# A change to a kernel

A Trainium2 kernel in raw Bass for eight cores. Each change is traced through the code before it is run; then its result is given, and at the end why.

## The inputs

From the reference program:

~~~python
kernel_name = 'mk_seq_postln_d1_jaxref_r8_9bd5e5'
_drawn_inputs = setup_inputs
def setup_inputs(seed: int=0):
    np.random.seed(seed)
    _w = jnp.asarray
    def _L0_attn_setup():
        import jax, jax.numpy as jnp
        import numpy as np
        B, S, E, H = (2, 256, 128, 16)
        D = E // H
        key = jax.random.key(seed)
        k1, k2, k3 = jax.random.split(key, 3)
        x = jax.random.normal(k1, (B, S, E), dtype=jnp.float32)
        lim_qkv = np.sqrt(6.0 / (E + 3 * E)).astype(np.float32)
        lim_out = np.sqrt(6.0 / (E + E)).astype(np.float32)
        w_qkv = jax.random.uniform(k2, (E, 3 * E), jnp.float32, -lim_qkv, lim_qkv)
        w_out = jax.random.uniform(k3, (E, E), jnp.float32, -lim_out, lim_out)
        return {'x': x, 'w_qkv': w_qkv, 'w_out': w_out}
    _L0_attn_in = _L0_attn_setup()
    def _L0_ffn_setup():
        import jax, jax.numpy as jnp
        import numpy as np
        E, H, I, K = (8, 128, 256, 2)
        B, S = (4, 256)
        key = jax.random.key(seed)
        k1, k2, k3, k4 = jax.random.split(key, 4)
        x = jax.random.normal(k1, (B, S, H), dtype=jnp.float32)
        router_w = jax.random.uniform(k2, (E, H), dtype=jnp.float32, minval=-1.0, maxval=1.0) / np.sqrt(H).astype(np.float32)
        w13 = jax.random.normal(k3, (E, H, 2 * I), dtype=jnp.float32) * 0.02
        w2 = jax.random.normal(k4, (E, I, H), dtype=jnp.float32) * 0.02
        return {'x': x, 'router_w': router_w, 'w13': w13, 'w2': w2}
    _L0_ffn_in = _L0_ffn_setup()
    _d = {'L0_attn_x': _L0_attn_in['x'], 'L0_attn_w_qkv': _L0_attn_in['w_qkv'], 'L0_attn_w_out': _L0_attn_in['w_out'], 'L0_ffn_router_w': _L0_ffn_in['router_w'], 'L0_ffn_w13': _L0_ffn_in['w13'], 'L0_ffn_w2': _L0_ffn_in['w2']}
    _x0 = _d['L0_attn_x']
    _d['L0_attn_x'] = jax.random.normal(jax.random.fold_in(jax.random.key(seed), 1), (4, 1024, 128), dtype=_x0.dtype)
    del _x0
    return _d
def setup_inputs(seed=0):
    import zlib
    import numpy as np
    out = dict(_drawn_inputs(seed))
    spreads = {}
    factors = {'L0_ffn_router_w': 8.0, 'L0_ffn_w13': 8.0, 'L0_ffn_w2': 8.0}
    for name, (base, spread) in spreads.items():
        noise = np.random.default_rng([zlib.crc32(name.encode()), seed]).standard_normal(out[name].shape)
        drawn = base * np.exp(spread * noise) if base else spread * noise
        out[name] = jnp.asarray(drawn.astype(out[name].dtype))
    for name, factor in factors.items():
        out[name] = (out[name] * factor).astype(out[name].dtype)
    return out
~~~

## The kernel

This version passes the check below.

~~~python
from contextlib import ExitStack
import concourse.bass as bass
from concourse import mybir
F32 = mybir.dt.float32
BF16 = mybir.dt.bfloat16
F32R = mybir.dt.float32r
U32 = mybir.dt.uint32
ALU = mybir.AluOpType
ACT = mybir.ActivationFunctionType
AX_X = mybir.AxisListType.X
CORES = 8
P = 128
B, S, E = 4, 1024, 128
H, D = 16, 8
OWN = B * S // CORES
BANK = 512
GROUPS = 2
G = OWN // GROUPS
GT = G // P
KEY_TILES = S // P
PAIRS = H // 2
PGS = GROUPS * PAIRS
QH = 4
QUADS = GROUPS * H // QH
KT = 2
PER_PAIR = KEY_TILES // KT
PER_QUAD = 2 * PER_PAIR
ENTRIES = PGS * PER_PAIR
SCALE = float(D) ** -0.5
EPS = 1e-5
PARTS = 2
Q_PART = [0, 0, 1]
K_PART = [0, 1, 0]
TERMS = len(Q_PART)
STRIDE = TERMS + 1
SLOT = STRIDE * D
SLOTS = P // SLOT
DEPTH = H // SLOTS
ROW_GROUPS = [(0, 1), (1, 2), (2, 4)]
AHEAD = 10
TURN_AFTER = 2
IDLE_FIRST, IDLE_STEP, IDLE_MORE = 32, 6, 3
IDLE_UNTIL = 8
IDLE_COLS = 256
UNITS = 2 * GT
LAG = 2
PBUF = 4
VCOLS = 32
NX, NI = 8, 256
TAKEN = 2
BLOCKS = NI // P
STEPS = GROUPS * NX
DLAG = 4
HBUF = 6
SILUS = 4
SLAG = 2
NORMS = 2 * GROUPS * GT
MINUS_ONES = -1.0058441162109375
def slot_of(pair):
    quad, odd = divmod(pair, 2)
    return 2 * (quad % 2), 2 * (quad // 2) + odd
def head_columns():
    head_at = {}
    for pair in range(PAIRS):
        slot, at = slot_of(pair)
        for head in range(2):
            head_at[slot + head, at] = 2 * pair + head
    return [head_at[slot, at] * D + d for half in range(0, DEPTH, 2) for slot in range(SLOTS) for d in range(D) for at in range(half, half + 2)]
def rows_of_heads():
    return [[float(row // SLOT), float(row % SLOT)] for row in range(P)]
def fill_order():
    fills = []
    for n in range(-AHEAD, ENTRIES):
        if n >= 0:
            fills.append(("scores", n))
        if n + AHEAD < ENTRIES:
            fills.append(("maxima", n + AHEAD))
    return fills
FILLS = fill_order()
FILL_OF = {fill: i for i, fill in enumerate(FILLS)}
BUFFERS = 3
def buffer_of(kind, n):
    return (FILL_OF[kind, n] + BUFFERS - 1) % BUFFERS
def fill_before(kind, n):
    i = FILL_OF[kind, n] - BUFFERS
    return FILLS[i] if i >= 0 else None
def turn_step(pg):
    return (pg + 1) * UNITS - AHEAD + TURN_AFTER
def pair_turned_at(n):
    return [pg for pg in range(PGS) if turn_step(pg) == n]
def need(engine, semaphore, count):
    if count > 0:
        engine.wait_ge(semaphore, count)
def post_ln_block(nc, head_rows, xT, xres, w_qkv, w_out, router_t, w13, w2, out):
    share_scratch = nc.dram_tensor("share_scratch", (GROUPS, NX * GT, P), F32).ap()
    with ExitStack() as ctx:
        def sb(name, shape, dt=F32):
            return ctx.enter_context(nc.sbuf_tensor(name, shape, dt))
        def bank(name, columns=BANK):
            return ctx.enter_context(nc.psum_tensor(name, [P, columns], F32))
        def sem(name):
            return ctx.enter_context(nc.semaphore(name))
        ident = sb("ident", [P, P])
        ident_r = sb("ident_r", [P, P], F32R)
        minus_half = sb("minus_half", [P, NORMS])
        expert = sb("expert", [P, NX])
        wqkv_sb = sb("wqkv_sb", [P, 3 * E])
        wout_sb = sb("wout_sb", [P, E])
        router_sb = sb("router_sb", [P, NX])
        w13_hi = sb("w13_hi", [P, NX, 2 * NI], F32R)
        w13_lo = sb("w13_lo", [P, NX, 2 * NI], F32R)
        w2_sb = sb("w2_sb", [P, NX, BLOCKS, E])
        w13_in = sb("w13_in", [P, WBUF, 2 * NI])
        zero_sb = sb("zero_sb", [P, IDLE_COLS], BF16)
        head_rows_sb = sb("head_rows_sb", [P, 2])
        QX = sb("QX", [P, DEPTH, OWN], F32R)
        KX = sb("KX", [P, DEPTH, S], F32R)
        VX = sb("VX", [P, KEY_TILES, H, VCOLS])
        probs = sb("probs", [P, PBUF, QH, G])
        maxima = sb("maxima", [P, 2, 2, 2, GT])
        row_max = sb("row_max", [P, 2, 2, GT])
        shift_sb = sb("shift_sb", [2 * GT, P], F32R)
        oT_sb = sb("oT_sb", [P, 2, P])
        inv_sum = sb("inv_sum", [P, QH, GT])
        att_sb = sb("att_sb", [P, GROUPS, GT, E])
        attT_sb = sb("attT_sb", [P, G])
        xres_sb = sb("xres_sb", [P, GROUPS, GT, E])
        res_sb = sb("res_sb", [P, GT, E])
        stats = sb("stats", [P, NORMS, 6])
        moment = sb("moment", [P, NORMS, 2])
        var = sb("var", [P, 2, NORMS])
        x1_sb = sb("x1_sb", [P, GT, E])
        x1T_sb = sb("x1T_sb", [P, G])
        x1T_hi = sb("x1T_hi", [P, GROUPS, G], F32R)
        x1T_lo = sb("x1T_lo", [P, GROUPS, G], F32R)
        ranked = sb("ranked", [P, GT, NX])
        ranked_at = sb("ranked_at", [P, GT, NX], U32)
        taken_at = sb("taken_at", [P, GT, TAKEN])
        taken = sb("taken", [P, GT, TAKEN, NX])
        prob = sb("prob", [P, GT, NX])
        weight = sb("weight", [P, 3, GT])
        taken_weight = sb("taken_weight", [P, GT, TAKEN])
        shares = sb("shares", [P, P // GT, GT])
        shares_sb = sb("shares_sb", [NX * GT, P])
        share_in = sb("share_in", [P, GROUPS, NX, G])
        out_sb = sb("out_sb", [P, GROUPS, GT, E])
        early = ExitStack()
        xT_sb = early.enter_context(nc.sbuf_tensor("xT_sb", [P, S], F32))
        q_parts = early.enter_context(nc.sbuf_tensor("q_parts", [P, PARTS, OWN], F32R))
        k_parts = early.enter_context(nc.sbuf_tensor("k_parts", [P, PARTS, S], F32R))
        early.close()
        silu_sb = sb("silu_sb", [P, SILUS, BLOCKS, G])
        hT = sb("hT", [P, HBUF, BLOCKS, G])
        yT_sb = sb("yT_sb", [P, G])
        wide = [bank(f"wide{i}", 2 * BANK) for i in range(BUFFERS)]
        psO = bank("psO")
        psM = bank("psM")
        psB = wide[0:2]
        psY = [wide[2][:, g * BANK:g * BANK + G] for g in range(GROUPS)]
        y_turned_in = [psM, psO]
        wqkv_in, x_in = [sem(f"{name}_weights_in") for name in "qkv"], [sem(f"x_in{i}") for i in range(2)]
        head_rows_in = sem("head_rows_in")
        weights_in, xres_in = sem("weights_in"), sem("xres_in")
        experts_in = [sem(f"experts_in{e}") for e in range(NX)]
        w_high, w_split = sem("w_high"), sem("w_split")
        ident_step, ident_ready, ident_rounded = sem("ident_step"), sem("ident_ready"), sem("ident_rounded")
        constants_ready, vx_ready = sem("constants_ready"), sem("vx_ready")
        zero_ready = sem("zero_ready")
        q_cleared, kx_cleared = sem("q_cleared"), sem("kx_cleared")
        projected, v_projected, v_kept = sem("projected"), sem("v_projected"), sem("v_kept")
        part_high, part_low = sem("part_high"), sem("part_low")
        k_rows_in, q_rows_in = ([sem(f"{name}_rows_in{i}") for i in range(len(ROW_GROUPS))] for name in "kq")
        keys_scored, max_done, row_max_ready = sem("keys_scored"), sem("max_done"), sem("row_max_ready")
        max_turned = sem("max_turned")
        shift_copied, shift_in = sem("shift_copied"), sem("shift_in")
        scores_ready, exp_done, pv_done = sem("scores_ready"), sem("exp_done"), sem("pv_done")
        out_copied, out_turned, normalized = sem("out_copied"), sem("out_turned"), sem("normalized")
        att_turned, attT_ready, proj_ready = sem("att_turned"), sem("attT_ready"), sem("proj_ready")
        residual_ready, var_ready, root_ready = sem("residual_ready"), sem("var_ready"), sem("root_ready")
        x1_ready, x1_turned = sem("x1_ready"), sem("x1_turned")
        x1T_ready, x1T_high, x1T_split = sem("x1T_ready"), sem("x1T_high"), sem("x1T_split")
        logits_ready, shifted_ready, ranked_ready, router_exp = sem("logits_ready"), sem("shifted_ready"), sem("ranked_ready"), sem("router_exp")
        gates_ready, shares_turned = sem("gates_ready"), sem("shares_turned")
        shares_copied, shares_stored = sem("shares_copied"), sem("shares_stored")
        shares_in = [sem(f"shares_in{g}") for g in range(GROUPS)]
        dve_step = sem("dve_step")
        gate_ready, up_ready, silu_done, up_used = sem("gate_ready"), sem("up_ready"), sem("silu_done"), sem("up_used")
        h_done = sem("h_done")
        y_ready, y_copied, y_turned = sem("y_ready"), sem("y_copied"), sem("y_turned")
        out_ready, out_stored = sem("out_ready"), sem("out_stored")
        SPLITS = [(k_parts[:, :, 0:BANK], wide[0][:, 0:BANK]), (k_parts[:, :, BANK:S], wide[0][:, BANK:2 * BANK]), (q_parts[:, :, :], psO[:, :])]
        K_SPLITS, ALL_SPLITS = 2, 3
        part_ready = [part_high, part_low]
        def lay_rows(engine, i, t, tile, parts, part, splits, laid):
            first, last = ROW_GROUPS[i]
            columns, pitch = parts.shape[2], parts.shape[1] * parts.shape[2]
            rows = tile[t:t + 1, first:first + 1, :].bitcast(F32)
            source = parts[first // 2 * (P // 2) + first % 2:, part, :].bitcast(F32)
            every = 2 // (last - first)
            engine.wait_ge(part_ready[part], splits)
            engine.dma_start(bass.AP(rows.tensor, rows.offset, [[STRIDE * DEPTH * columns, P // STRIDE], [columns, last - first], [1, columns]]),
                             bass.AP(source.tensor, source.offset, [[every * pitch, P // 2 // every], [1, columns]])).then_inc(laid[i], 16)
        def lay_q(engine, i, t):
            lay_rows(engine, i, t, QX, q_parts, Q_PART[t], ALL_SPLITS, q_rows_in)
        def lay_k(engine, i, t):
            lay_rows(engine, i, t, KX, k_parts, K_PART[t], K_SPLITS, k_rows_in)
        Q_TERMS = list(range(TERMS))
        K_TERMS = sorted(range(TERMS), key=lambda t: K_PART[t])
        block = ctx.enter_context(nc.Block())
        @block.sync
        def _(sp):
            sp.dma_start(wqkv_sb[:, E:2 * E], w_qkv[:, E:2 * E]).then_inc(wqkv_in[1], 16)
            sp.dma_start(xT_sb[:, 0:BANK], xT[:, 0:BANK]).then_inc(x_in[0], 16)
            sp.dma_start(wqkv_sb[:, 0:E], w_qkv[:, 0:E]).then_inc(wqkv_in[0], 16)
            sp.dma_start(xT_sb[:, BANK:S], xT[:, BANK:S]).then_inc(x_in[1], 16)
            sp.dma_start(wqkv_sb[:, 2 * E:3 * E], w_qkv[:, 2 * E:3 * E]).then_inc(wqkv_in[2], 16)
            sp.dma_start(head_rows_sb[:, :], head_rows).then_inc(head_rows_in, 16)
            def load_expert(e):
                sp.dma_start(w13_in[:, e % WBUF, :], w13[e]).then_inc(experts_in[e], 16)
                sp.dma_start(w2_sb[:, e, :, :], w2[e].rearrange("(k p) h -> p k h", p=P)).then_inc(experts_in[e], 16)
            for e in range(WBUF):
                load_expert(e)
            sp.wait_ge(kx_cleared, 1)
            sp.wait_ge(q_cleared, 1)
            for i in range(len(ROW_GROUPS)):
                for t in K_TERMS:
                    lay_k(sp, i, t)
                if i > 0:
                    for t in Q_TERMS:
                        lay_q(sp, i, t)
            sp.dma_start(wout_sb[:, :], w_out).then_inc(weights_in, 16)
            sp.dma_start(router_sb[:, :], router_t).then_inc(weights_in, 16)
            sp.dma_start(xres_sb[:, :, :, :], xres.rearrange("p (g t h) -> p g t h", g=GROUPS, t=GT)).then_inc(xres_in, 16)
            def load_shift(pg):
                g, pair = divmod(pg, PAIRS)
                slot, at = slot_of(pair)
                sp.wait_ge(shift_copied, pg + 1)
                row = slot * SLOT + TERMS
                first = QX[row:row + 1, at:at + 1, g * G:(g + 1) * G].bitcast(F32)
                sp.dma_start(bass.AP(first.tensor, first.offset, [[SLOT * DEPTH * OWN, 2], [P, GT], [1, P]]),
                             shift_sb[:, :].bitcast(F32)).then_inc(shift_in, 16)
            def spread_shares(g):
                sp.wait_ge(shares_copied, g + 1)
                sp.dma_start(share_scratch[g], shares_sb[:, :]).then_inc(shares_stored, 16)
                sp.wait_ge(shares_stored, (g + 1) * 16)
                for first, last in ((0, 2), (2, NX)):
                    row = share_scratch[g:g + 1, first * GT:last * GT, :].rearrange("o r p -> o (r p)")
                    sp.dma_start(share_in[:, g, first:last, :].rearrange("p e t -> p (e t)"),
                                 row.to_broadcast([P, (last - first) * G])).then_inc(shares_in[g], 16)
            for pg in range(PGS):
                load_shift(pg)
                if pg < NX - WBUF:
                    e = WBUF + pg
                    sp.wait_ge(w_split, e - WBUF + 1)
                    load_expert(e)
            for g in range(GROUPS):
                spread_shares(g)
            for g in range(GROUPS):
                sp.wait_ge(out_ready, g + 1)
                sp.dma_start(out[:, g * GT * E:(g + 1) * GT * E].rearrange("p (t h) -> p t h", t=GT),
                             out_sb[:, g, :, :]).then_inc(out_stored, 16)
            sp.wait_ge(out_stored, GROUPS * 16)
        @block.gpsimd
        def _(pool):
            nc.gpsimd.memset(KX[:, :, :].rearrange("p a t -> p (a t)").bitcast(F32), -1.0).then_inc(kx_cleared, 1)
            nc.gpsimd.memset(ident[:, :], 0.0).then_inc(ident_step, 1)
            pool.wait_ge(ident_step, 1)
            nc.gpsimd.affine_select(out=ident[:, :], in_=ident[:, :], compare_op=ALU.not_equal, fill=1.0, base=0,
                                    pattern=[[-1, P]], channel_multiplier=1).then_inc(ident_ready, 1)
            nc.gpsimd.memset(VX[:, :, :, :], 0.0).then_inc(ident_step, 1)
            pool.wait_ge(ident_step, 2)
            nc.gpsimd.memset(VX[:, :, :, D:D + 1], 1.0).then_inc(vx_ready, 1)
            pool.wait_ge(q_cleared, 1)
            for t in Q_TERMS:
                lay_q(pool, 0, t)
            nc.gpsimd.memset(minus_half[:, :], -0.5)
            for e in range(NX):
                nc.gpsimd.memset(expert[:, e:e + 1], float(e))
            nc.gpsimd.memset(shares[:, :, :], 0.0).then_inc(constants_ready, 1)
            def low_weights(e):
                pool.wait_ge(w_high, e + 1)
                nc.gpsimd.tensor_tensor(w13_lo[:, e, :], w13_in[:, e % WBUF, :], w13_hi[:, e, :].bitcast(F32), ALU.subtract).then_inc(w_split, 1)
            def root(n):
                pool.wait_ge(var_ready, n + 1)
                blocks = slice(n * GT, (n + 1) * GT)
                nc.gpsimd.tensor_tensor(var[:, 0, blocks], moment[:, blocks, 1], minus_half[:, blocks], ALU.pow).then_inc(root_ready, 1)
            def low_tokens(g):
                pool.wait_ge(x1T_high, g + 1)
                nc.gpsimd.tensor_tensor(x1T_lo[:, g, :], x1T_sb[:, :], x1T_hi[:, g, :].bitcast(F32), ALU.subtract).then_inc(x1T_split, 1)
            for e in range(NX):
                low_weights(e)
            root(0)
            low_tokens(0)
            root(1)
            low_tokens(1)
            root(2)
            root(3)
        @block.tensor
        def _(pe):
            def project(i):
                half, which = ((0, 1), (1, 1), (0, 0))[i]
                pe.wait_ge(wqkv_in[which], 16)
                pe.wait_ge(x_in[half], 16)
                nc.tensor.matmul(SPLITS[i][1], wqkv_sb[:, which * E:(which + 1) * E], xT_sb[:, half * BANK:(half + 1) * BANK],
                                 start=True, stop=True).then_inc(projected, 1)
            for i in range(len(SPLITS)):
                project(i)
            pe.wait_ge(wqkv_in[2], 16)
            for u in range(KEY_TILES):
                nc.tensor.matmul(wide[1][:, u * P:(u + 1) * P], xT_sb[:, u * P:(u + 1) * P], wqkv_sb[:, 2 * E:3 * E],
                                 start=True, stop=True).then_inc(v_projected, 1)
            def idle_products(count, target, adds=False):
                for _ in range(count):
                    nc.tensor.matmul(target, zero_sb[:, 0:P], zero_sb[:, 0:target.shape[1]], start=not adds, stop=not adds)
            def buffer_free(kind, n):
                former = fill_before(kind, n)
                if former is not None:
                    pe.wait_ge(exp_done if former[0] == "scores" else max_done, former[1] + 1)
            def score_max(m):
                pg, v = divmod(m, UNITS)
                g, pair = divmod(pg, PAIRS)
                tile, half = divmod(v, 2)
                slot, at = slot_of(pair)
                for i, (first, last) in enumerate(ROW_GROUPS):
                    if (g, v) == (0, 0) and slot == 0 and at == first:
                        pe.wait_ge(k_rows_in[i], TERMS * 16)
                        pe.wait_ge(q_rows_in[i], TERMS * 16)
                if m == 1:
                    pe.wait_ge(part_low, 2)
                if m == 2:
                    pe.wait_ge(v_kept, 2)
                buffer_free("maxima", m)
                target = wide[buffer_of("maxima", m)]
                for head in range(2):
                    rows = slice((slot + head) * SLOT, (slot + head + 1) * SLOT)
                    token = g * G + tile * P
                    last = nc.tensor.matmul(target[:, head * BANK:(head + 1) * BANK], QX[rows, at, token:token + P],
                                            KX[rows, at, half * BANK:(half + 1) * BANK], start=True, stop=True)
                last.then_inc(keys_scored, 1)
            def score(n):
                pg, j = divmod(n, PER_PAIR)
                g, pair = divmod(pg, PAIRS)
                slot, at = slot_of(pair)
                if j == 0:
                    pe.wait_ge(shift_in, (pg + 1) * 16)
                buffer_free("scores", n)
                target = wide[buffer_of("scores", n)]
                for k in range(KT):
                    keys = slice((j * KT + k) * P, (j * KT + k + 1) * P)
                    for head in range(2):
                        rows = slice((slot + head) * SLOT, (slot + head + 1) * SLOT)
                        last = nc.tensor.matmul(target[:, head * BANK + k * G:head * BANK + (k + 1) * G], KX[rows, at, keys],
                                                QX[rows, at, g * G:(g + 1) * G], start=True, stop=True)
                last.then_inc(scores_ready, 1)
            def times_v(n):
                pg, j = divmod(n, PER_PAIR)
                pair = pg % PAIRS
                pe.wait_ge(exp_done, n + 1)
                if j == 0:
                    need(pe, out_copied, pg)
                elif n < IDLE_UNTIL:
                    idle_products(IDLE_MORE, psO[:, pg % 2 * P:(pg % 2 + 1) * P], adds=True)
                for k in range(KT):
                    for head in range(2):
                        for t in range(GT):
                            at = (head * GT + t) * VCOLS
                            last = nc.tensor.matmul(psO[at:at + VCOLS, pg % 2 * P:(pg % 2 + 1) * P], VX[:, j * KT + k, 2 * pair + head, :],
                                                    probs[:, n % PBUF, head * KT + k, t * P:(t + 1) * P],
                                                    start=(j == 0 and k == 0), stop=(j == PER_PAIR - 1 and k == KT - 1))
                last.then_inc(pv_done, 1)
            misc_reader = []
            def take_misc(reader, count):
                if misc_reader:
                    pe.wait_ge(*misc_reader.pop())
                misc_reader.append((reader, count))
            def turn_max(pg):
                take_misc(shift_copied, pg + 1)
                pe.wait_ge(row_max_ready, pg + 1)
                nc.tensor.transpose(psM[0:2 * GT, 0:P], row_max[:, pg % 2].rearrange("p h t -> p (h t)"), ident[:, :]).then_inc(max_turned, 1)
            def turn_out(i):
                take_misc(normalized, i + 1)
                pe.wait_ge(out_copied, 2 * (i + 1))
                for odd in range(2):
                    last = nc.tensor.transpose(psM[:, odd * P:(odd + 1) * P], oT_sb[:, odd, :], ident[:, :])
                last.then_inc(out_turned, 1)
            def turn_att(g):
                take_misc(attT_ready, g + 1)
                pe.wait_ge(normalized, (g + 1) * QUADS // GROUPS)
                for t in range(GT):
                    last = nc.tensor.transpose(psM[:, t * P:(t + 1) * P], att_sb[:, g, t, :], ident[:, :])
                last.then_inc(att_turned, 1)
            def project_out(g):
                take_misc(residual_ready, g + 1)
                if g == 0:
                    pe.wait_ge(weights_in, 2 * 16)
                for t in range(GT):
                    last = nc.tensor.matmul(psM[:, t * P:(t + 1) * P], attT_sb[:, t * P:(t + 1) * P], wout_sb[:, :], start=True, stop=True)
                last.then_inc(proj_ready, 1)
            def turn_x1(g):
                take_misc(x1T_ready, g + 1)
                pe.wait_ge(x1_ready, g + 1)
                for t in range(GT):
                    last = nc.tensor.transpose(psM[:, t * P:(t + 1) * P], x1_sb[:, t, :], ident[:, :])
                last.then_inc(x1_turned, 1)
            def route(g):
                take_misc(ranked_ready, g + 1)
                for t in range(GT):
                    last = nc.tensor.matmul(psM[:, t * NX:(t + 1) * NX], x1T_sb[:, t * P:(t + 1) * P], router_sb[:, :], start=True, stop=True)
                last.then_inc(logits_ready, 1)
            def turn_shares(g):
                take_misc(shares_copied, g + 1)
                pe.wait_ge(gates_ready, g + 1)
                nc.tensor.transpose(psM[:, 0:P], shares[:, :, :].rearrange("p e t -> p (e t)"), ident[:, :]).then_inc(shares_turned, 1)
            def turn_y(g):
                if g == 0:
                    take_misc(out_ready, 1)
                pe.wait_ge(y_copied, g + 1)
                for t in range(GT):
                    last = nc.tensor.transpose(y_turned_in[g][:, t * P:(t + 1) * P], yT_sb[:, t * P:(t + 1) * P], ident[:, :])
                last.then_inc(y_turned, 1)
            pe.wait_ge(zero_ready, 1)
            pe.wait_ge(part_low, 3)
            idle_products(IDLE_FIRST, psO[:, 0:G])
            for n in range(-AHEAD, ENTRIES + LAG):
                if 0 <= n < ENTRIES:
                    score(n)
                if n + AHEAD < ENTRIES:
                    score_max(n + AHEAD)
                if n < LAG:
                    idle_products(IDLE_STEP, psO[:, 0:G])
                if n >= LAG:
                    times_v(n - LAG)
                for pg in pair_turned_at(n):
                    if pg == 0:
                        pe.wait_ge(ident_ready, 1)
                    turn_max(pg)
                if n > PER_QUAD and n % PER_QUAD == LAG + 1 and n < ENTRIES:
                    turn_out(n // PER_QUAD - 1)
                if n == AT_TURN:
                    turn_att(0)
                if n == AT_PROJECT:
                    project_out(0)
                if n == AT_X1:
                    turn_x1(0)
                if n == AT_ROUTE:
                    route(0)
                if n == AT_SHARES:
                    turn_shares(0)
            def three_passes(target, high, low, high_t, low_t):
                nc.tensor.matmul(target, high, high_t, start=True, stop=False)
                nc.tensor.matmul(target, high, low_t, start=False, stop=False)
                return nc.tensor.matmul(target, low, high_t, start=False, stop=True)
            def gate_or_up(f, which):
                g, e = divmod(f, NX)
                tokens = x1T_hi[:, g, :], x1T_lo[:, g, :]
                for blk in range(BLOCKS):
                    cols = slice(which * NI + blk * P, which * NI + (blk + 1) * P)
                    at = which * BANK + blk * G
                    last = three_passes(psB[f % 2][:, at:at + G], w13_hi[:, e, cols], w13_lo[:, e, cols], *tokens)
                return last
            def gate(f):
                if f % NX == 0:
                    pe.wait_ge(x1T_split, f // NX + 1)
                need(pe, silu_done, f - 1)
                gate_or_up(f, 0).then_inc(gate_ready, 1)
            def up(f):
                need(pe, up_used, f - 1)
                gate_or_up(f, 1).then_inc(up_ready, 1)
            def down(f):
                g, e = divmod(f, NX)
                y_bank = psY[g]
                if e == 0:
                    nc.tensor.matmul(y_bank, ident_r[:, :], x1T_hi[:, g, :], start=True, stop=False)
                    nc.tensor.matmul(y_bank, ident_r[:, :], x1T_lo[:, g, :], start=False, stop=False)
                pe.wait_ge(h_done, f + 1)
                for blk in range(BLOCKS):
                    last = nc.tensor.matmul(y_bank, w2_sb[:, e, blk, :], hT[:, f % HBUF, blk, :], start=False,
                                            stop=(e == NX - 1 and blk == BLOCKS - 1))
                last.then_inc(y_ready, 1)
            pe.wait_ge(exp_done, ENTRIES)
            pe.wait_ge(w_split, NX)
            pe.wait_ge(max_done, ENTRIES)
            pe.wait_ge(ident_rounded, 1)
            for f in range(STEPS + DLAG):
                if f < STEPS:
                    gate(f)
                if f == 0:
                    turn_out(QUADS - 1)
                if f == 1:
                    turn_att(1)
                if f == 5:
                    turn_x1(1)
                if f < STEPS:
                    up(f)
                if f == 6:
                    route(1)
                if f == 1:
                    project_out(1)
                if f >= DLAG:
                    down(f - DLAG)
                if f == NX:
                    turn_shares(1)
                if f == NX + 5:
                    turn_y(0)
            turn_y(1)
        @block.scalar
        def _(act):
            def high_part(i):
                parts, source = SPLITS[i]
                act.wait_ge(projected, i + 1)
                nc.scalar.copy(parts[:, 0, :], source).then_inc(part_high, 1)
            def keep_v(half):
                tiles = KEY_TILES // 2
                act.wait_ge(v_projected, (half + 1) * tiles)
                act.wait_ge(vx_ready, 1)
                nc.scalar.copy(VX[:, half * tiles:(half + 1) * tiles, :, 0:D],
                               wide[1][:, half * BANK:(half + 1) * BANK].rearrange("p (u h d) -> p u h d", u=tiles, d=D)).then_inc(v_kept, 1)
            def high_weights(e):
                act.wait_ge(experts_in[e], 2 * 16)
                nc.scalar.copy(w13_hi[:, e, :], w13_in[:, e % WBUF, :]).then_inc(w_high, 1)
            def exponentiate(n):
                act.wait_ge(scores_ready, n + 1)
                need(act, pv_done, n - PBUF + 1)
                nc.scalar.activation(probs[:, n % PBUF].rearrange("p h t -> p (h t)"), wide[buffer_of("scores", n)][:, :], ACT.Exp, scale=SCALE).then_inc(exp_done, 1)
            def copy_shift(pg):
                act.wait_ge(max_turned, pg + 1)
                need(act, shift_in, pg * 16)
                nc.scalar.copy(shift_sb[:, :], psM[0:2 * GT, 0:P]).then_inc(shift_copied, 1)
            def copy_out(pg):
                act.wait_ge(pv_done, (pg + 1) * PER_PAIR)
                need(act, out_turned, pg // 2)
                nc.scalar.copy(oT_sb[:, pg % 2, :], psO[:, pg % 2 * P:(pg % 2 + 1) * P]).then_inc(out_copied, 1)
            def copy_attT(g):
                act.wait_ge(att_turned, g + 1)
                need(act, proj_ready, g)
                nc.scalar.copy(attT_sb[:, :], psM[:, 0:G]).then_inc(attT_ready, 1)
            def copy_x1T(g):
                act.wait_ge(x1_turned, g + 1)
                need(act, logits_ready, g)
                need(act, x1T_split, g)
                nc.scalar.copy(x1T_sb[:, :], psM[:, 0:G]).then_inc(x1T_ready, 1)
                act.wait_ge(x1T_ready, g + 1)
                nc.scalar.copy(x1T_hi[:, g, :], x1T_sb[:, :]).then_inc(x1T_high, 1)
            def router_exps(g):
                act.wait_ge(shifted_ready, g + 1)
                nc.scalar.activation(prob[:, :, :], prob[:, :, :], ACT.Exp).then_inc(router_exp, 1)
            def copy_shares(g):
                act.wait_ge(shares_turned, g + 1)
                need(act, shares_stored, g * 16)
                nc.scalar.copy(shares_sb[:, :], psM[0:NX * GT, 0:P]).then_inc(shares_copied, 1)
            for i in range(len(SPLITS)):
                high_part(i)
            for half in range(2):
                keep_v(half)
            act.wait_ge(ident_ready, 1)
            nc.scalar.copy(ident_r[:, :], ident[:, :]).then_inc(ident_rounded, 1)
            for e in range(4):
                high_weights(e)
            for n in range(-AHEAD, ENTRIES):
                for pg in pair_turned_at(n - 1):
                    copy_shift(pg)
                if n >= 0:
                    exponentiate(n)
                if n % PER_PAIR == LAG - 1 and n > PER_PAIR:
                    copy_out(n // PER_PAIR - 1)
                if n % 4 == 2 and n > 0 and 4 + n // 4 < NX:
                    high_weights(4 + n // 4)
                if n == AT_TURN:
                    copy_attT(0)
                if n == AT_X1:
                    copy_x1T(0)
                if n == AT_ROUTE:
                    router_exps(0)
                if n == AT_SHARES:
                    copy_shares(0)
            copy_out(PGS - 1)
            def silu(f):
                act.wait_ge(gate_ready, f + 1)
                need(act, h_done, f - SILUS + 1)
                nc.scalar.activation(silu_sb[:, f % SILUS].rearrange("p b t -> p (b t)"), psB[f % 2][:, 0:BANK], ACT.Silu).then_inc(silu_done, 1)
            def copy_y(g):
                act.wait_ge(y_ready, (g + 1) * NX)
                need(act, y_turned, g)
                nc.scalar.copy(yT_sb[:, :], psY[g]).then_inc(y_copied, 1)
            for f in range(STEPS):
                silu(f)
                if f == 0:
                    copy_attT(1)
                if f == 5:
                    copy_x1T(1)
                if f == NX:
                    copy_shares(1)
                if f == 7:
                    router_exps(1)
                if f == NX + 4:
                    copy_y(0)
            copy_y(1)
        @block.vector
        def _(dve):
            nc.vector.memset(QX[:, :, :].rearrange("p a t -> p (a t)").bitcast(F32), 0.0).then_inc(q_cleared, 1)
            nc.vector.memset(zero_sb[:, :], 0.0).then_inc(zero_ready, 1)
            def low_part(i):
                parts, source = SPLITS[i]
                dve.wait_ge(part_high, i + 1)
                nc.vector.tensor_tensor(parts[:, 1, :], source, parts[:, 0, :].bitcast(F32), ALU.subtract).then_inc(part_low, 1)
            for i in range(len(SPLITS)):
                low_part(i)
            def find_max(m):
                pg, v = divmod(m, UNITS)
                tile, half = divmod(v, 2)
                dve.wait_ge(keys_scored, m + 1)
                nc.vector.tensor_reduce(maxima[:, pg % 2, half, :, tile], wide[buffer_of("maxima", m)][:, :].rearrange("p (h k) -> p h k", h=2),
                                        AX_X, ALU.max).then_inc(max_done, 1)
            def join_max(pg):
                dve.wait_ge(max_done, (pg + 1) * UNITS)
                need(dve, max_turned, pg - 1)
                nc.vector.tensor_tensor(row_max[:, pg % 2], maxima[:, pg % 2, 0], maxima[:, pg % 2, 1], ALU.max).then_inc(row_max_ready, 1)
            made = [0]
            def step(instruction):
                instruction.then_inc(dve_step, 1)
                made[0] += 1
            def settle():
                dve.wait_ge(dve_step, made[0])
            def link(instruction):
                step(instruction)
                settle()
            def normalize(i):
                g, quad = divmod(i, QUADS // GROUPS)
                turned = psM[:, 0:G].rearrange("p (h t c) -> p h t c", t=GT, c=VCOLS)
                dve.wait_ge(out_turned, i + 1)
                link(nc.vector.reciprocal(inv_sum[:, :, :], turned[:, :, :, D]))
                heads = att_sb[:, g, :, quad * QH * D:(quad + 1) * QH * D].rearrange("p t (h d) -> p h t d", d=D)
                nc.vector.tensor_tensor(heads, turned[:, :, :, 0:D], inv_sum[:, :, :].unsqueeze(3).to_broadcast([P, QH, GT, D]),
                                        ALU.mult).then_inc(normalized, 1)
            def statistics(n, src, t):
                step(nc.vector.bn_stats(stats[:, n * GT + t, :], src[:, t, :]))
            def moments(n):
                settle()
                for block in range(n * GT, (n + 1) * GT):
                    last = nc.vector.bn_aggr(moment[:, block, :], stats[:, block, :])
                step(last)
            def add_eps(n):
                settle()
                variances = moment[:, n * GT:(n + 1) * GT, 1]
                nc.vector.tensor_scalar(variances, variances, EPS, None, ALU.add).then_inc(var_ready, 1)
            def inverse_root(n):
                blocks = slice(n * GT, (n + 1) * GT)
                dve.wait_ge(root_ready, n + 1)
                inverse, factor = (var[:, m, blocks] for m in range(2))
                link(nc.vector.tensor_tensor(factor, inverse, inverse, ALU.mult))
                link(nc.vector.tensor_tensor(factor, factor, moment[:, blocks, 1], ALU.mult))
                link(nc.vector.tensor_scalar(factor, factor, -0.5, 1.5, ALU.mult, ALU.add))
                link(nc.vector.tensor_tensor(inverse, inverse, factor, ALU.mult))
            def residual(g):
                dve.wait_ge(proj_ready, g + 1)
                if g == 0:
                    dve.wait_ge(xres_in, 16)
                nc.vector.tensor_tensor(res_sb[:, :, :], psM[:, 0:G].rearrange("p (t h) -> p t h", t=GT), xres_sb[:, g], ALU.add).then_inc(residual_ready, 1)
            def residual_statistics(g, t):
                dve.wait_ge(residual_ready, g + 1)
                statistics(g, res_sb, t)
            def norm1(g):
                need(dve, x1_turned, g)
                for t in range(GT):
                    n = g * GT + t
                    last = nc.vector.tensor_scalar(x1_sb[:, t, :], res_sb[:, t, :], moment[:, n, 0:1], var[:, 0, n:n + 1],
                                                   ALU.subtract, ALU.mult)
                last.then_inc(x1_ready, 1)
            def rank_logits(g):
                dve.wait_ge(logits_ready, g + 1)
                for t in range(GT):
                    last = nc.vector.max(ranked[:, t, :], psM[:, t * NX:(t + 1) * NX])
                link(last)
                nc.vector.tensor_tensor(prob[:, :, :], ranked[:, :, :], ranked[:, :, 0:1].to_broadcast([P, GT, NX]),
                                        ALU.subtract).then_inc(shifted_ready, 1)
                for t in range(GT):
                    last = nc.vector.max_index(ranked_at[:, t, :], ranked[:, t, :], psM[:, t * NX:(t + 1) * NX])
                last.then_inc(ranked_ready, 1)
            def mark_taken(g):
                if g == 0:
                    dve.wait_ge(constants_ready, 1)
                dve.wait_ge(ranked_ready, g + 1)
                link(nc.vector.tensor_copy(taken_at[:, :, :], ranked_at[:, :, 0:TAKEN]))
                for t in range(GT):
                    last = nc.vector.tensor_tensor(taken[:, t], taken_at[:, t, :].unsqueeze(2).to_broadcast([P, TAKEN, NX]),
                                                   expert[:, :].unsqueeze(1).to_broadcast([P, TAKEN, NX]), ALU.is_equal)
                step(last)
            def share(g):
                dve.wait_ge(router_exp, g + 1)
                total, pair, inverse = (weight[:, k] for k in range(3))
                nc.vector.tensor_tensor(pair, prob[:, :, 0], prob[:, :, 1], ALU.add)
                link(nc.vector.tensor_reduce(total, prob[:, :, :], AX_X, ALU.add))
                link(nc.vector.scalar_tensor_tensor(out=pair, in0=total, scalar=1e-6, in1=pair, op0=ALU.mult, op1=ALU.add))
                link(nc.vector.reciprocal(inverse, pair))
                link(nc.vector.tensor_tensor(taken_weight[:, :, :], prob[:, :, 0:TAKEN], inverse.unsqueeze(2).to_broadcast([P, GT, TAKEN]), ALU.mult))
                for t in range(GT):
                    last = nc.vector.tensor_tensor(taken[:, t], taken[:, t], taken_weight[:, t, :].unsqueeze(2).to_broadcast([P, TAKEN, NX]), ALU.mult)
                link(last)
                need(dve, shares_turned, g)
                nc.vector.tensor_tensor(shares[:, 0:NX, :].rearrange("p e t -> p t e"), taken[:, :, 0, :], taken[:, :, 1, :],
                                        ALU.add).then_inc(gates_ready, 1)
            for n in range(-AHEAD, ENTRIES):
                m = n + AHEAD
                if m < ENTRIES:
                    find_max(m)
                    if m % UNITS == UNITS - 1:
                        join_max(m // UNITS)
                if n > PER_QUAD and n % PER_QUAD == LAG + 1:
                    normalize(n // PER_QUAD - 1)
                if n == AT_PROJECT:
                    residual(0)
                for t in range(GT):
                    if n == AT_PROJECT + 1 + t:
                        residual_statistics(0, t)
                if n == AT_PROJECT + 1 + GT:
                    moments(0)
                if n == AT_PROJECT + 2 + GT:
                    add_eps(0)
                if n == AT_X1 - 2:
                    inverse_root(0)
                    norm1(0)
                if n == AT_ROUTE:
                    rank_logits(0)
                    mark_taken(0)
                    share(0)
            def up_times(f):
                dve.wait_ge(silu_done, f + 1)
                dve.wait_ge(up_ready, f + 1)
                silu = silu_sb[:, f % SILUS]
                nc.vector.tensor_tensor(silu, psB[f % 2][:, BANK:2 * BANK].rearrange("p (b t) -> p b t", b=BLOCKS), silu, ALU.mult).then_inc(up_used, 1)
            def share_times(f):
                g, e = divmod(f, NX)
                if e == 0:
                    dve.wait_ge(shares_in[g], 2 * 16)
                dve.wait_ge(up_used, f + 1)
                need(dve, y_ready, f - HBUF + 1)
                nc.vector.tensor_tensor(hT[:, f % HBUF], silu_sb[:, f % SILUS], share_in[:, g, e, :].unsqueeze(1).to_broadcast([P, BLOCKS, G]),
                                        ALU.mult).then_inc(h_done, 1)
            def norm2(g):
                dve.wait_ge(y_turned, g + 1)
                sums = y_turned_in[g][:, 0:G].rearrange("p (t h) -> p t h", t=GT)
                for t in range(GT):
                    n = (GROUPS + g) * GT + t
                    last = nc.vector.tensor_scalar(out_sb[:, g, t, :], sums[:, t, :], moment[:, n, 0:1], var[:, 0, n:n + 1],
                                                   ALU.subtract, ALU.mult)
                last.then_inc(out_ready, 1)
            def statistics2(g):
                dve.wait_ge(y_turned, g + 1)
                for t in range(GT):
                    statistics(GROUPS + g, y_turned_in[g][:, 0:G].rearrange("p (t h) -> p t h", t=GT), t)
                moments(GROUPS + g)
                add_eps(GROUPS + g)
            normalize(QUADS - 1)
            for f in range(STEPS):
                up_times(f)
                if f == 1:
                    residual(1)
                    for t in range(GT):
                        residual_statistics(1, t)
                    moments(1)
                    add_eps(1)
                if f == 3:
                    inverse_root(1)
                    norm1(1)
                if f == 6:
                    rank_logits(1)
                    mark_taken(1)
                if f == 7:
                    share(1)
                if f >= SLAG:
                    share_times(f - SLAG)
                if f == NX + 5:
                    statistics2(0)
            for f in range(STEPS - SLAG, STEPS):
                share_times(f)
            inverse_root(2)
            norm2(0)
            statistics2(1)
            inverse_root(3)
            norm2(1)
WBUF = 4
AT_TURN = ENTRIES // GROUPS + 13
AT_PROJECT = AT_TURN + 2
AT_X1 = ENTRIES - AHEAD + 3
AT_ROUTE = AT_X1 + 1
AT_SHARES = AT_X1 + 4
def kernel(L0_attn_x, L0_attn_w_qkv, L0_attn_w_out, L0_ffn_router_w, L0_ffn_w13, L0_ffn_w2):
    import numpy as np
    import concourse.bacc as bacc
    from concourse.bass_utils import run_bass_kernel_spmd
    x = np.asarray(L0_attn_x)
    w_qkv = np.asarray(L0_attn_w_qkv)
    order = np.asarray(head_columns())
    shared = {
        "head_rows": np.asarray(rows_of_heads(), dtype=np.float32),
        "w_qkv": np.ascontiguousarray(np.concatenate([w_qkv[:, order], w_qkv[:, E + order], w_qkv[:, 2 * E:]], axis=1)),
        "w_out": np.ascontiguousarray(L0_attn_w_out),
        "router_t": np.ascontiguousarray(np.asarray(L0_ffn_router_w).T),
        "w13": np.ascontiguousarray(L0_ffn_w13),
        "w2": np.ascontiguousarray(L0_ffn_w2),
    }
    in_maps = []
    for core in range(CORES):
        b, s = divmod(core, CORES // B)
        halves = x[b].reshape(CORES // B, OWN, E)
        own, other = halves[s], halves[1 - s]
        in_maps.append({
            "xT": np.ascontiguousarray(np.concatenate([own, other]).T),
            "xres": np.ascontiguousarray(own.reshape(GROUPS * GT, P, E).transpose(1, 0, 2).reshape(P, GROUPS * GT * E)),
            **shared,
        })
    names = ["head_rows", "xT", "xres", "w_qkv", "w_out", "router_t", "w13", "w2"]
    nc = bacc.Bacc("TRN2", target_bir_lowering=False, num_devices=CORES)
    args = [nc.dram_tensor(n, in_maps[0][n].shape, mybir.dt.from_np(in_maps[0][n].dtype), kind="ExternalInput").ap() for n in names]
    out = nc.dram_tensor("out", (P, GROUPS * GT * E), F32, kind="ExternalOutput").ap()
    post_ln_block(nc, *args, out)
    results = run_bass_kernel_spmd(nc, in_maps, core_ids=list(range(CORES))).results
    got = np.stack([results[core]["out"] for core in range(CORES)])
    return got.reshape(B, CORES // B, P, GROUPS * GT, E).transpose(0, 1, 3, 2, 4).reshape(B, S, E)
~~~

## The check

Each version is built for the chip and then run in the instruction-level simulator with its race detector on. The run must end, and the outputs must be finite and agree with the reference within bounds. A version can fail by a data race, a semaphore race, a deadlock, NaN or inf, wrong values, a read of memory that it has not written, or a refusal by the build. The simulator fills memory that was never written with NaN and refuses most reads of bytes that still belong to an earlier tile. The race detector takes semaphore waits and drains, with what follows from them, as order. Queue order serves between TensorE's matmuls and transposes, except in the row-tile case below; on another engine it does not order a compute instruction's write after an earlier compute instruction's read, whatever the distance. It also counts as data races, when nothing orders them, two engines on one PSUM bank and 32-partition quadrant, reads included; two matmuls from different row tiles of one tiling mode into one bank and quadrant; and two Pool instructions in which different Q7 cores both read or both write the same 16 partitions, the cores being counted from each operand's start partition. A wait on an engine's compute instruction covers its earlier compute instructions. Most reads of SBUF or PSUM bytes last written under another tensor's name are refused, padding included.

## Change 1, to the kernel above

~~~diff
--- before.py
+++ after.py
@@ -37,8 +37,8 @@
 SLOTS = P // SLOT
 DEPTH = H // SLOTS
 ROW_GROUPS = [(0, 1), (1, 2), (2, 4)]
-AHEAD = 10
-TURN_AFTER = 2
+AHEAD = 8
+TURN_AFTER = 1
 IDLE_FIRST, IDLE_STEP, IDLE_MORE = 32, 6, 3
 IDLE_UNTIL = 8
 IDLE_COLS = 256
@@ -118,8 +118,7 @@
         VX = sb("VX", [P, KEY_TILES, H, VCOLS])
         probs = sb("probs", [P, PBUF, QH, G])
         maxima = sb("maxima", [P, 2, 2, 2, GT])
-        row_max = sb("row_max", [P, 2, 2, GT])
-        shift_sb = sb("shift_sb", [2 * GT, P], F32R)
+        row_max = sb("row_max", [P, 2, GT, 2 * SLOT])
         oT_sb = sb("oT_sb", [P, 2, P])
         inv_sum = sb("inv_sum", [P, QH, GT])
         att_sb = sb("att_sb", [P, GROUPS, GT, E])
@@ -172,7 +171,7 @@
         k_rows_in, q_rows_in = ([sem(f"{name}_rows_in{i}") for i in range(len(ROW_GROUPS))] for name in "kq")
         keys_scored, max_done, row_max_ready = sem("keys_scored"), sem("max_done"), sem("row_max_ready")
         max_turned = sem("max_turned")
-        shift_copied, shift_in = sem("shift_copied"), sem("shift_in")
+        row_max_cleared, shift_laid = sem("row_max_cleared"), sem("shift_laid")
         scores_ready, exp_done, pv_done = sem("scores_ready"), sem("exp_done"), sem("pv_done")
         out_copied, out_turned, normalized = sem("out_copied"), sem("out_turned"), sem("normalized")
         att_turned, attT_ready, proj_ready = sem("att_turned"), sem("attT_ready"), sem("proj_ready")
@@ -194,7 +193,7 @@
         def lay_rows(engine, i, t, tile, parts, part, splits, laid):
             first, last = ROW_GROUPS[i]
             columns, pitch = parts.shape[2], parts.shape[1] * parts.shape[2]
-            rows = tile[t:t + 1, first:first + 1, :].bitcast(F32)
+            rows = tile[t + 1:t + 2, first:first + 1, :].bitcast(F32)
             source = parts[first // 2 * (P // 2) + first % 2:, part, :].bitcast(F32)
             every = 2 // (last - first)
             engine.wait_ge(part_ready[part], splits)
@@ -231,14 +230,6 @@
             sp.dma_start(wout_sb[:, :], w_out).then_inc(weights_in, 16)
             sp.dma_start(router_sb[:, :], router_t).then_inc(weights_in, 16)
             sp.dma_start(xres_sb[:, :, :, :], xres.rearrange("p (g t h) -> p g t h", g=GROUPS, t=GT)).then_inc(xres_in, 16)
-            def load_shift(pg):
-                g, pair = divmod(pg, PAIRS)
-                slot, at = slot_of(pair)
-                sp.wait_ge(shift_copied, pg + 1)
-                row = slot * SLOT + TERMS
-                first = QX[row:row + 1, at:at + 1, g * G:(g + 1) * G].bitcast(F32)
-                sp.dma_start(bass.AP(first.tensor, first.offset, [[SLOT * DEPTH * OWN, 2], [P, GT], [1, P]]),
-                             shift_sb[:, :].bitcast(F32)).then_inc(shift_in, 16)
             def spread_shares(g):
                 sp.wait_ge(shares_copied, g + 1)
                 sp.dma_start(share_scratch[g], shares_sb[:, :]).then_inc(shares_stored, 16)
@@ -248,7 +239,6 @@
                     sp.dma_start(share_in[:, g, first:last, :].rearrange("p e t -> p (e t)"),
                                  row.to_broadcast([P, (last - first) * G])).then_inc(shares_in[g], 16)
             for pg in range(PGS):
-                load_shift(pg)
                 if pg < NX - WBUF:
                     e = WBUF + pg
                     sp.wait_ge(w_split, e - WBUF + 1)
@@ -264,6 +254,7 @@
         def _(pool):
             nc.gpsimd.memset(KX[:, :, :].rearrange("p a t -> p (a t)").bitcast(F32), -1.0).then_inc(kx_cleared, 1)
             nc.gpsimd.memset(ident[:, :], 0.0).then_inc(ident_step, 1)
+            nc.gpsimd.memset(row_max[:, :, :, :], 0.0).then_inc(row_max_cleared, 1)
             pool.wait_ge(ident_step, 1)
             nc.gpsimd.affine_select(out=ident[:, :], in_=ident[:, :], compare_op=ALU.not_equal, fill=1.0, base=0,
                                     pattern=[[-1, P]], channel_multiplier=1).then_inc(ident_ready, 1)
@@ -342,7 +333,7 @@
                 g, pair = divmod(pg, PAIRS)
                 slot, at = slot_of(pair)
                 if j == 0:
-                    pe.wait_ge(shift_in, (pg + 1) * 16)
+                    pe.wait_ge(shift_laid, 2 * (pg + 1))
                 buffer_free("scores", n)
                 target = wide[buffer_of("scores", n)]
                 for k in range(KT):
@@ -374,9 +365,11 @@
                     pe.wait_ge(*misc_reader.pop())
                 misc_reader.append((reader, count))
             def turn_max(pg):
-                take_misc(shift_copied, pg + 1)
+                take_misc(shift_laid, 2 * (pg + 1))
                 pe.wait_ge(row_max_ready, pg + 1)
-                nc.tensor.transpose(psM[0:2 * GT, 0:P], row_max[:, pg % 2].rearrange("p h t -> p (h t)"), ident[:, :]).then_inc(max_turned, 1)
+                for t in range(GT):
+                    last = nc.tensor.transpose(psM[0:SLOT + 1, t * P:(t + 1) * P], row_max[:, pg % 2, t, 0:SLOT + 1], ident[:, :])
+                last.then_inc(max_turned, 1)
             def turn_out(i):
                 take_misc(normalized, i + 1)
                 pe.wait_ge(out_copied, 2 * (i + 1))
@@ -523,9 +516,12 @@
                 need(act, pv_done, n - PBUF + 1)
                 nc.scalar.activation(probs[:, n % PBUF].rearrange("p h t -> p (h t)"), wide[buffer_of("scores", n)][:, :], ACT.Exp, scale=SCALE).then_inc(exp_done, 1)
             def copy_shift(pg):
+                g, pair = divmod(pg, PAIRS)
+                slot, at = slot_of(pair)
                 act.wait_ge(max_turned, pg + 1)
-                need(act, shift_in, pg * 16)
-                nc.scalar.copy(shift_sb[:, :], psM[0:2 * GT, 0:P]).then_inc(shift_copied, 1)
+                for head in range(2):
+                    row = (slot + head) * SLOT
+                    nc.scalar.copy(QX[row:row + 1, at, g * G:(g + 1) * G], psM[head * SLOT:head * SLOT + 1, 0:G]).then_inc(shift_laid, 1)
             def copy_out(pg):
                 act.wait_ge(pv_done, (pg + 1) * PER_PAIR)
                 need(act, out_turned, pg // 2)
@@ -614,7 +610,10 @@
             def join_max(pg):
                 dve.wait_ge(max_done, (pg + 1) * UNITS)
                 need(dve, max_turned, pg - 1)
-                nc.vector.tensor_tensor(row_max[:, pg % 2], maxima[:, pg % 2, 0], maxima[:, pg % 2, 1], ALU.max).then_inc(row_max_ready, 1)
+                if pg == 0:
+                    dve.wait_ge(row_max_cleared, 1)
+                heads = row_max[:, pg % 2].rearrange("p t (h r) -> p h t r", r=SLOT)
+                nc.vector.tensor_tensor(heads[:, :, :, 0], maxima[:, pg % 2, 0], maxima[:, pg % 2, 1], ALU.max).then_inc(row_max_ready, 1)
             made = [0]
             def step(instruction):
                 instruction.then_inc(dve_step, 1)
~~~

### Trace

1. The hunks in order.
 - `AHEAD` goes from 10 to 8 and `TURN_AFTER` from 2 to 1, which moves `FILLS`, `turn_step`, `AT_X1`, `AT_ROUTE` and `AT_SHARES`.
 - `row_max` becomes [P, 2, GT, 2*SLOT]; `shift_sb` goes.
 - Semaphores `shift_copied` and `shift_in` go; `row_max_cleared` and `shift_laid` come.
 - `lay_rows` starts at row `t + 1` instead of `t`.
 - SP loses `load_shift` and its call.
 - Pool gains a memset of `row_max`.
 - `score` waits `shift_laid` at `2 * (pg + 1)`.
 - `turn_max` makes GT transposes into psM[0:33].
 - `copy_shift` makes two ACT copies from psM into QX.
 - `join_max` writes column 0 of each SLOT block of `row_max`.

2. Constants. OWN = 4*1024/8 = 512, G = 256, GT = 2, UNITS = 4, KEY_TILES = 8, PER_PAIR = 4, PAIRS = 8, PGS = 16, ENTRIES = 64, PER_QUAD = 8, SLOT = 4*8 = 32. The new `turn_step(pg)` is 4(pg+1) - 8 + 1 = 4pg - 3; the old one was 4pg - 4. `AT_TURN` = 32 + 13 = 45, `AT_PROJECT` = 47, `AT_X1` = 59, `AT_ROUTE` = 60, `AT_SHARES` = 63.

3. Space. `row_max` grows from 32 to 1024 bytes per partition and `shift_sb` frees 512, a net growth of 480 bytes. The tensors come to roughly 163 KiB with the late group, against about 208 KiB usable by the Trainium skill's SBUF page. This closes.

4. Rows of QX and KX. Does a term row run past the end or meet the shift row? The largest start is 3, and 3 + 4*31 = 127, inside the tensor. Rows 0, 4, 8... of KX keep -1.0 and those of QX keep 0.0 from the memsets. The shift goes to row `(slot + head) * SLOT`, that is 0, 32, 64 or 96, where KX holds -1.0. Each product therefore subtracts the shift once, as before.

5. Operands of the new ACT copies. The source is psM partition 0 or 32, the output one partition at 0, 32, 64 or 96, 256 columns of a 4-byte type in SBUF. ScalarE may read PSUM, and writing an F32R tile is what `x1T_hi` already gets from this engine. The transposes write partitions 0..32 at columns 0..255 of one bank. Columns 1..31 of each block of `row_max` are zero from Pool, and DVE waits `row_max_cleared` before its first join. PE reaches those zeros through `row_max_ready`, so no unwritten bytes are read.

6. Could PE read a QX shift row while ACT writes it? The maxima of pg read it as zero. Those matmuls are followed by `keys_scored`, `max_done`, `row_max_ready` and `max_turned`, and only then does ACT write. The scores of pg wait for `shift_laid` at 2(pg+1): two increments per pg, all from ACT in order. Other pairs use another slot, `at` or group columns. No overlap remains.

7. Double buffers under the shorter lead. `find_max` for pg+2 overwrites `maxima[pg % 2]`, which `join_max(pg)` read. The matmul for unit 4pg+8 is issued at n = 4pg, after `turn_max(pg)` at n = 4pg-3, which waited `row_max_ready` at pg+1. DVE then waits `keys_scored` for that unit, so the write is ordered. `row_max[pg % 2]` is guarded by `need(dve, max_turned, pg - 1)`.

8. First trips of the turn. pg 0 turns at n = -3. PE has issued maxima up to unit 5 by then, so units 0..3 exist. ACT runs `copy_shift(0)` at n = -2, because it iterates `pair_turned_at(n - 1)`. `score(0)` at n = 0 waits for `shift_laid` 2, which is reached. `turn_out(0)` at n = 11 takes psM from pg 3, turned at 9 and copied by ACT at 10, before anything on ACT needs `out_turned` from it. These trips run.

9. A middle trip, where psM passes between owners. The old turns fell on n ≡ 0 mod 4; the new ones fall on n ≡ 1 mod 4, and 45 ≡ 1. Which pair turns at 45? 4*12 - 3 = 45, so pg 12. On PE at n = 45 the order is `for pg in pair_turned_at(n)`, hence `turn_max(12)`, then `if n == AT_TURN: turn_att(0)`. `turn_max(12)` leaves `(shift_laid, 26)` in `misc_reader`. `turn_att(0)` starts with `take_misc(attT_ready, 1)`, which makes PE wait for `shift_laid` >= 26 before the transposes that increment `att_turned`.

10. Who brings `shift_laid` from 24 to 26? Only `copy_shift(12)`, on ACT at n = 46, since `pair_turned_at(45)` is the list consulted there. At n = 45 ACT consults `pair_turned_at(44)`, which is empty, then runs `exponentiate(45)` and `copy_out(10)`, then `if n == AT_TURN: copy_attT(0)`. That function begins `act.wait_ge(att_turned, g + 1)`, a wait for 1. Its only producer for g = 0 is `turn_att(0)` on PE.

11. The cycle is closed: PE waits for `shift_laid` 26, which stands behind ACT's wait for `att_turned` 1, which stands behind PE's wait. ScalarE's queue is strict FIFO by the Trainium skill's PSUM page, so `copy_shift(12)` cannot pass `copy_attT(0)`. PE's partial reordering only pulls weight loads ahead, by its TensorE page, and does not pass a wait. Is there another increment of either semaphore? `shift_laid` is incremented nowhere else, and `att_turned` only in `turn_att`. In the kernel above, pg 12 turned at 44 and was copied at the start of ACT's step 45, before `copy_attT(0)`, so the two never crossed.

12. Remaining places. `turn_out(6)` and `turn_x1(0)` share n = 59, but the reader between them is DVE's `normalize(6)`, and ACT's `copy_x1T(0)` does not hold that back. The removed SP waits were needed only by the shift DMA; `load_expert` keeps its `w_split` wait.

13. Weighing. No race, unwritten read or illegal operand was found before step 45. The circular wait at n = 45 depends on no timing and is met on every schedule, so the run is expected to stop there with PE and ACT waiting on each other and no output stored.

Verdict before the run: it deadlocks (chance of passing: 3 in 100).

### Result

The version deadlocked.

~~~text
DeadlockException: Deadlock detected!
simulate(): machine quiescent with 16 timeline(s) still parked — deadlock:
  Core 0: ACT waits for PE, PE waits for ACT.
  Core 0: ACT is stuck at I-2091 (TensorCopy, kernel.py:532): att_turned (Sem
~~~

## Trying a fix

Step 11 found this fault: the message's ACT wait on `att_turned` at a TensorCopy is the one in `copy_attT(0)`, while PE waits in `turn_att(0)`, likely for `shift_laid` 26. The message is cut there. Moving `AT_TURN` to 46 puts `copy_shift(12)` ahead of `copy_attT(0)`.

~~~diff
--- before.py
+++ after.py
@@ -779,5 +779,5 @@
             norm2(1)
 WBUF = 4
-AT_TURN = ENTRIES // GROUPS + 13
+AT_TURN = ENTRIES // GROUPS + 14
 AT_PROJECT = AT_TURN + 2
 AT_X1 = ENTRIES - AHEAD + 3
~~~

At step 46 ACT runs `copy_shift(12)` first, so PE's wait for 26 ends and `turn_att(0)` releases ACT. `AT_PROJECT` becomes 48; pair 13 turns at 49, after DVE's `residual(0)` at 48. Moments and epsilon fall at 51 and 52, before `inverse_root(0)` at 57. `AT_X1` and later steps stay. The remaining risk is a race that the deadlock hid, which looks small. Chance of passing: 88 in 100.

The patched version passed the check.

The pass confirms that with `AT_TURN` at 46 both queues get past the crossing, and no race hidden behind it was reported; the patched version was not run on a chip. The patch cures the fault by putting `copy_shift(12)` before `copy_attT(0)` in ACT's queue, and adds no wait. It gives up one step of lead for `turn_att(0)` and `project_out(0)`. The first try's "likely for `shift_laid` 26" guesses at a left-out line, though the code bears it out.

## Why change 1 failed

The deciding rule is in the code, with the strict FIFO of ScalarE's queue from the Trainium skill's PSUM page: a later copy cannot pass a wait ahead of it. Before the change the turns fell on n ≡ 0 mod 4, so ACT's copy of pair 12 headed the step in which `copy_attT(0)` stood. A chip would hang too, since the queues and waits are the same there (not run).

The trace in hindsight. The verdict was right, and by the real cause: steps 9 to 11 decided it. Recounted, 4*12 - 3 = 45, 32 + 13 = 45 and 2 * 13 = 26 hold, as does the old turn at 44. Step 6 holds as well: the maxima of a pair come before the copy of its shift and the scores after it. The pass of the patched version supports the new row layout, the ACT copies into QX and the `row_max` buffers, in the simulator only and not each tested alone.

To carry over. When a change shifts the step at which one engine issues a hand-over through a shared bank, recompute every fixed step that uses the same bank. Where the readers of two successive owners stand on one in-order queue, check that the earlier owner's reader is issued before the reader that waits for the next owner. Readers on different engines need no such order, as long as their waits close no cycle.
